# A change to a kernel

A Trainium2 kernel in Tile for eight cores. Each change is traced through the code before it is run; then its result is given, and at the end why.

## The inputs

From the reference program:

~~~python
kernel_name = 'mk_decoder_postln_d1_seqx_r2_634e94'
~~~

The reference program's inputs, by name, type and shape, before any split over the cores:

~~~text
x: bfloat16 [2, 2048, 512]
ctx_1024: bfloat16 [2, 77, 512]
L0_attn_qkv_w: bfloat16 [512, 1536]
L0_attn_qkv_b: bfloat16 [1536]
L0_attn_proj_w: bfloat16 [512, 512]
L0_attn_proj_b: bfloat16 [512]
L0_xattn_Wq: bfloat16 [512, 512]
L0_xattn_Wk: bfloat16 [512, 512]
L0_xattn_Wv: bfloat16 [512, 512]
L0_xattn_Wo: bfloat16 [512, 512]
L0_xattn_bo: bfloat16 [512]
L0_xattn_gx: bfloat16 [512]
L0_xattn_bx: bfloat16 [512]
L0_xattn_gl: bfloat16 [512]
L0_xattn_bl: bfloat16 [512]
L0_ffn_router_w: bfloat16 [8, 512]
L0_ffn_w1: bfloat16 [8, 512, 2048]
L0_ffn_b1: bfloat16 [8, 2048]
L0_ffn_w2: bfloat16 [8, 2048, 512]
L0_ffn_b2: bfloat16 [8, 512]
~~~

## The kernel

This version passes the check below. Parts that the changes do not touch are left out, as marked.

~~~python
import numpy as np
import ml_dtypes
import concourse.bass as bass
import concourse.mybir as mybir
from concourse.kernels.custom_comms.mesh import tile_mesh_allgather_device, tile_mesh_alltoall_device
F32, BF, F16, I32 = mybir.dt.float32, mybir.dt.bfloat16, mybir.dt.float16, mybir.dt.int32
ACT = mybir.ActivationFunctionType
OP = mybir.AluOpType
AX = mybir.AxisListType
SYNC = mybir.DependencyInfo(mybir.DependencyClass.Sync, mybir.DependencyReason.DATA)
GROUPS = [list(range(8))]
ALL = ("core_a", "core_b", "hbm")
EPS = 1e-5
SHIFT = 45.0
W = 516
CAP = 768
NB = CAP // 128
CAPA = 384
NA = CAPA // 128
# ... lines 20 to 28 left out
def kernel(tc, ins, outs):
    nc = tc.nc
    V, S, G, T = nc.vector, nc.scalar, nc.gpsimd, nc.tensor
    out_flat = outs[0][:, :, :].rearrange("b n d -> (b n) d")
    pid = nc.partition_id()
    g = pid % 4
    bt = pid // 4
    bt_v = nc.vector.partition_id() // 4
    def const(arr, name):
# ... lines 38 to 51 stand in the diff
    cfa[:, :, 1:9] = np.arange(8) - 8
    cfa[:, :, 9] = (np.arange(128) // 32) % 2 == 0
    cfa[:, :, 10] = (np.arange(128) // 32) % 2
    cfa[:, :, 11:19] = np.arange(8)
    for core in range(8):
        for r in range(2):
            cfa[core, :, 19 + 32 * r : 35 + 32 * r] = np.arange(16) < r * 8 + core
            cfa[core, :, 35 + 32 * r : 51 + 32 * r] = np.arange(16) == r * 8 + core
    c_cf = const(cfa, "c_cf")
    from contextlib import ExitStack
    with ExitStack() as es:
        P1 = es.enter_context(tc.sbuf_pool(name="p1", bufs=1))
        P2 = es.enter_context(tc.sbuf_pool(name="p2", bufs=2))
        PP = es.enter_context(tc.psum_pool(name="pp", bufs=1))
        DR = es.enter_context(tc.tile_pool(name="dr", bufs=1, space=bass.MemoryType.DRAM))
        xpool = ExitStack()
        PX = xpool.enter_context(tc.sbuf_pool(name="px", bufs=1))
        def ps_m(shape, dt=F32):
            return PP.tile(shape, dt, tag="m", bufs=2, name="ps_m")
        xin = []
        xsh = ins["x"][:, :, :].rearrange("o (q t p) d -> q p (o t) d", q=4, p=128)
        for q in range(4):
            xin.append(PX.tile([128, 4, 512], BF, tag=f"xin{q}", bufs=1, name=f"xin{q}"))
# ... lines 75 to 87 left out
        eid, io8 = cf[:, 0:1], cf[:, 1:9]
# ... lines 89 to 94 left out
        ones = P1.tile([128, 128], BF, name="ones")
# ... lines 96 to 98 left out
        idh = P1.tile([128, 128], F16, name="idh")
# ... lines 100 to 102 left out
        b1 = P1.tile([128, 16], F32, name="b1")
# ... lines 104 to 106 left out
        def qk_bias():
            pt = ps_m([128, 2], BF)
            T.transpose(pt[:], vq[:], idb[0:2, 0:2])
            V.tensor_copy(bqk32[:], pt[:])
        def small_vectors():
            pt = ps_m([128, 68], BF)
# ... lines 113 to 131 left out
        def kmat(name, key):
            t = (PX if name in ("wk", "wv") else P1).tile([128, 4, 512], BF, name=name)
            nc.sync.dma_start(t[:], ins[key][:, :].rearrange("(k p) n -> p k n", p=128))
            return t
        wk, wv = kmat("wk", "L0_xattn_Wk"), kmat("wv", "L0_xattn_Wv")
        wq, wo = kmat("wq", "L0_xattn_Wq"), kmat("wo", "L0_xattn_Wo")
# ... lines 138 to 145 stand in the diff
            p = vv.shape[0]
            y = P2.tile([p, n], F32, name="nt_y" + tag)
            t = P2.tile([p, n], F32, name="nt_t" + tag)
            V.tensor_scalar(y[:].bitcast(I32), vv.bitcast(I32), -0.5, 1597463007.0, op0=OP.mult, op1=OP.add)
            for _ in range(3):
                V.tensor_tensor(t[:], y[:], y[:], op=OP.mult)
                V.scalar_tensor_tensor(t[:], t[:], -0.5, vv, op0=OP.mult, op1=OP.mult)
                V.scalar_tensor_tensor(y[:], t[:], 1.5, y[:], op0=OP.add, op1=OP.mult)
            return y
        def stats(src, p, tag):
            st = P2.tile([p, 6], F32, name="st" + tag)
            mv = P2.tile([p, 2], F32, name="mv" + tag)
# ... lines 158 to 160 left out
        mhalf = P1.tile([128, 2], F32, name="mhalf")
        V.memset(mhalf[:], -0.5)
        def rs_pair(mv, p, tag):
            vv = P2.tile([p, 2], F32, name="vv" + tag)
            rs = P2.tile([p, 2], F32, name="rs" + tag)
# ... lines 166 to 184 left out
        def x_transpose(i, t2):
            pt = ps_m([128, 4, 256], BF)
# ... lines 187 to 209 left out
        class Fill:
            def __init__(self):
                self.q, self.now, self.due, self.pe, self.scale = [], 0, None, True, 1
            def add(self, gen, delay=0, pe=True):
                self.q.append((self.now + delay, pe, gen))
            def step(self, pe=True):
                self.now += 1
                ran = False
                while self.q:
                    start, first_pe, gen = self.q[0]
                    if self.due is None:
                        due, need = start, first_pe
                    else:
                        due, need = self.due, self.pe
                    if self.now < due or (need and not pe):
                        break
# ... lines 226 to 231 stand in the diff
                        self.due = None
                return ran
            def drain(self):
                while self.q:
                    self.step()
        fill, fill2 = Fill(), Fill()
        scores, probs, acc = {}, {}, {}
        chk = P1.tile([128, 96], F32, name="chk")
        def warm(n):
            w = PP.tile([128, 512], F32, tag="s", bufs=2, name="warm")
            for _ in range(n):
                T.matmul(w[:], ones[:], wide[:], start=True, stop=True)
        negmax, sel4 = {}, []
        def row_max(r):
# ... lines 246 to 250 left out
            for qt in range(4):
                for hp in range(2):
                    for h in range(2):
                        r0 = h * 64
                        m2 = P2.tile([128, 2], F32, name="m2")
# ... lines 256 to 263 left out
            pt = ps_m([4, 512], BF)
# ... lines 265 to 278 left out
        def s_exp(r, kc, hp):
            pt = PX.tile([128, 2, 512], BF, name="pt", bufs=6)
# ... lines 281 to 294 left out
        def finish(r):
            o, sm = acc.pop(r)
            if r < 3:
                ob = PX.tile([128, 512], F32, name="ob")
                V.tensor_copy(ob[:], o[:])
            else:
                ob = o
            tr = PX.tile([128, 512], F32, name="tr")
            V.transpose(tr[:], sm[:])
            rq = chk[:, r * 16 : r * 16 + 16]
            V.reciprocal(rq, tr[:].rearrange("p (j i) -> p j i", i=32)[:, :, 0])
            rx = PX.tile([128, 512], F32, name="rx")
            V.tensor_copy(rx[:].rearrange("p (j i) -> p j i", i=32), rq.unsqueeze(2).broadcast_to([128, 16, 32]))
            rc = PX.tile([128, 512], F32, name="rc")
            V.transpose(rc[:], rx[:])
            snd = P2.tile([128, 2, 4, 128], BF, name="snd")
            V.tensor_tensor(snd[:, 0].rearrange("p a b -> p (a b)"), ob[:], rc[:], op=OP.mult)
            V.tensor_copy(snd[:, 1], snd[:, 0])
            return snd[:].rearrange("p b q t -> p (b q) t")
        def attention(on_round):
# ... lines 315 to 319 left out
            for i, (r, kc) in enumerate(seq):
                for hp in range(2):
                    s_exp(r, kc, hp)
                    if hp == 0 and i > 0:
                        av_mm(*seq[i - 1], quiet=not ran)
                        ran = False
                        if kc == 0:
                            on_round(r - 1, finish(r - 1))
                    ran |= fill.step(pe=hp == 0 or i > 13)
                    ran |= fill2.step()
# ... lines 330 to 336 stand in the diff
        xpb = P1.tile([128, 4, 512], F32, name="xpb")
        bob = P1.tile([128, 512], F32, name="bob")
        bqc = P1.tile([128, 4], F32, name="bqc")
        def setup():
            small_vectors()
            mv = stats(ctx[:], 77, "c")
            vv = P2.tile([77, 1], F32, name="vvc")
            V.tensor_scalar(vv[:], mv[:, 1:2], 1.0, EPS, op0=OP.mult, op1=OP.add)
            rsc = P2.tile([77, 1], F32, name="rsc")
            G.tensor_tensor(rsc[:], vv[:], mhalf[0:77, 0:1], op=OP.pow)
            blb = PX.tile([128, 4], BF, name="blb")
# ... lines 348 to 354 left out
            pt = ps_m([128, 4, 128], BF)
# ... lines 356 to 385 left out
            p = ps_m([128, 4])
# ... lines 387 to 391 left out
        evs = P1.tile([128, 4, 8], F32, name="evs")
        agx = DR.tile([4, 8, 128, W], F16, name="agx")
        agf = DR.tile([4, 8, 128, 512], BF, name="agf")
        evo = P1.tile([128, 2], F32, name="evo")
        fins = [P1.tile([128, 512], BF, name=f"fin{r}") for r in range(4)]
# ... lines 397 to 408 stand in the diff
            rs = rs_pair(mv, 128, "a")
            z = P2.tile([128, 512], BF, name="z", bufs=1)
            V.tensor_scalar(z[:], res[:], mv[:, 0:1], rs[:, 1:2], op0=OP.subtract, op1=OP.mult)
# ... lines 412 to 434 stand in the diff
                xmT = []
                for par in range(2):
                    sq = PP.tile([128, 4, 77], F32, tag="s", bufs=2, name="sq")
                    for m in range(4):
                        T.matmul(sq[:, m], QT[64 * par : 64 * par + 64, m], KT[64 * par : 64 * par + 64, m], start=True, stop=True)
                    mq = P2.tile([128, 4], F32, name="mq")
                    V.tensor_reduce(mq[:], sq[:], op=OP.max, axis=AX.X)
                    mn = P2.tile([128, 4], BF, name="mn")
                    V.tensor_scalar(mn[:], mq[:], -1.0, None, op0=OP.mult)
                    st = PP.tile([4, 128], BF, tag="s", bufs=2, name="sqt")
                    T.transpose(st[:], mn[:], idb[:])
                    t = PX.tile([4, 128], BF, name="xmT", bufs=2)
                    V.tensor_copy(t[:], st[:])
                    xmT.append(t)
            for m in range(4):
                for par in range(2):
# ... lines 451 to 460 stand in the diff
                for m in range(4):
                    T.matmul(pa[:, m], pe[:, par, m], Vc[:, 2 * m + par], start=True, stop=True)
# ... lines 463 to 480 stand in the diff
            rs = rs_pair(mv, 128, "b")
            xx = P2.tile([128, W], F16, name="xx")
# ... lines 483 to 495 stand in the diff
            nm = P2.tile([128, 1], F32, name="nm")
            V.tensor_reduce(nm[:], lg[:], op=OP.max, axis=AX.X)
            nn = P2.tile([128, 1], F32, name="nn")
            V.tensor_scalar(nn[:], nm[:], -1.0, None, op0=OP.mult)
            eq = P2.tile([128, 8], F32, name="eq")
            V.tensor_scalar(eq[:], lg[:], nm[:], None, op0=OP.is_ge)
            V.tensor_tensor(eq[:], eq[:], io8, op=OP.mult)
            ev = P2.tile([128, 1], F32, name="ev")
            V.tensor_reduce(ev[:], eq[:], op=OP.min, axis=AX.X)
            V.tensor_scalar(ev[:], ev[:], 8.0, None, op0=OP.add)
# ... lines 506 to 512 stand in the diff
            V.reciprocal(se[:], se[:])
            V.tensor_copy(xx[:, 512:513], se[:])
            V.memset(xx[:, 513:W], 0.0)
            tile_mesh_allgather_device(tc, agx[r], xx[:], "R p f -> S R p f", replica_groups=GROUPS, stream="x")
            if r == 3:
                gelu_ready = P2.tile([1, 1], F32, name="gelu_ready")
# ... lines 519 to 524 stand in the diff
        V.memset(doneF[:], 0.0)
        def ranks(mk, m, n, tag):
            pp = ps_m([128, 2, m, n])
            T.matmul(pp[:, 0], tri, mk[:], start=True, stop=True)
            T.matmul(pp[:, 1], ones[:], mk[:], start=True, stop=True)
            tot = P1.tile([128, m, n + 1], F32, name="tot" + tag)
            V.memset(tot[:], -1.0)
            for i in range(m):
                V.tensor_tensor_scan(tot[:, i, 1 : n + 1], onesf[:, 0:n], pp[:, 1, i], -1.0, op0=OP.mult, op1=OP.add)
# ... lines 534 to 540 stand in the diff
            V.tensor_scalar(posi[:, 1], posi[:, 0], 127, None, op0=OP.bitwise_and)
            lo = P1.tile([128, n], F32, name="lo" + tag)
            V.tensor_copy(lo[:], posi[:, 1])
            lob = P1.tile([128, n], BF, name="lob" + tag)
            V.tensor_copy(lob[:], posi[:, 1])
            hi = P1.tile([128, n], F32, name="hi" + tag)
            V.tensor_tensor(hi[:], pos, lo[:], op=OP.subtract)
            rhs = P1.tile([128, n, nt + 1, nb], BF, name="rhs" + tag)
            for h in range(nb):
# ... lines 550 to 585 stand in the diff
        own = P1.tile([128, 2], I32, name="own")
        def route_early():
            ev2 = evs[:, 0:2].rearrange("p r R -> p (r R)")
            mk = P1.tile([128, 1, 16], BF, name="mka")
            V.tensor_scalar(mk[:, 0], ev2, eid, None, op0=OP.is_equal)
            yield 1
            pos = ranks(mk, 1, 16, "a")
# ... lines 593 to 599 stand in the diff
            e1 = PX.tile([128, 16, 8], BF, name="e1")
            io7 = cf[:, 11:19]
            V.tensor_tensor(e1[:], ev2.unsqueeze(2).broadcast_to([128, 16, 8]), io7.unsqueeze(1).broadcast_to([128, 16, 8]), op=OP.is_equal)
            yield 1
            pq = ps_m([128, 2, 16, 8])
            T.matmul(pq[:, 0], tri, e1[:], start=True, stop=True)
            T.matmul(pq[:, 1], ones[:], e1[:], start=True, stop=True)
            for r in range(2):
                eo = PX.tile([128, 8], F32, name=f"eo{r}")
                V.tensor_scalar(eo[:], io7, evo[:, r : r + 1], None, op0=OP.is_equal)
                m = [cf[:, 19 + 32 * r + 16 * i : 35 + 32 * r + 16 * i].unsqueeze(2).broadcast_to([128, 16, 8]) for i in range(2)]
                t1 = PX.tile([128, 16, 8], F32, name=f"t1{r}")
                V.tensor_tensor(t1[:], pq[:, 1], m[0], op=OP.mult)
                t2 = PX.tile([128, 16, 8], F32, name=f"t2{r}")
                V.tensor_tensor(t2[:], pq[:, 0], m[1], op=OP.mult)
                V.tensor_tensor(t1[:], t1[:], t2[:], op=OP.add)
                V.tensor_tensor(t1[:], t1[:], eo[:].unsqueeze(1).broadcast_to([128, 16, 8]), op=OP.mult)
                q = PX.tile([128, 1], F32, name=f"q{r}")
                V.tensor_reduce(q[:], t1[:].rearrange("p a b -> p (a b)"), op=OP.add, axis=AX.X)
                big = PX.tile([128, 1], F32, name=f"big{r}")
                V.tensor_scalar(big[:], q[:], CAPA + 0.5, 8192.0, op0=OP.is_ge, op1=OP.mult)
                V.scalar_tensor_tensor(q[:], evo[:, r : r + 1], float(CAPA), q[:], op0=OP.mult, op1=OP.add)
# ... lines 622 to 679 stand in the diff
            V.scalar_tensor_tensor(zz[:], py[:], pr[:], xg[:, 0:512], op0=OP.mult, op1=OP.add)
# ... lines 681 to 705 stand in the diff
        def store_round(r):
            yd = PM.tile([128, 8, 512], BF, name="yd", bufs=2)
# ... lines 708 to 720 stand in the diff
                    next(gen)
# ... lines 722 to 729 stand in the diff
                if group:
# ... lines 731 to 736 stand in the diff
            V.tensor_copy(pf[:], oall[:, :, NL + 1 : NL + 1 + NK])
# ... lines 738 to 747 stand in the diff
            V.tensor_reduce(cm[:], fl[:, 0], op=OP.max, axis=AX.X)
            ci = P1.tile([1, 1], I32, name="ci")
            V.tensor_copy(ci[:], cm[:])
            return ci
        def run(gen):
            for _ in gen:
                pass
        def redo_all():
            for r in range(4):
# ... lines 757 to 762 left out
                rcv = P2.tile([128, 8, 128], BF, name="rcv")
                tile_mesh_alltoall_device(tc, rcv[:], finish(r), replica_groups=GROUPS, stream="a")
                run(phase2(r, rcv, safe=True))
# ... lines 766 to 774 stand in the diff
            if r == 0:
                nc.sync.dma_start(w1[:], ins["L0_ffn_w1"][:, :, :].rearrange("o (k p) f -> p (o k) f", p=128))
                nc.sync.dma_start(w2[:], ins["L0_ffn_w2"][:, :, :].rearrange("o (k p) d -> p (o k) d", p=128))
            fill.add(phase2(r, rcv), 7, pe=False)
        NL = 3
        ET = mybir.EngineType
        with tc.manual_schedule(engines={ET.PE, ET.Activation, ET.DVE, ET.Pool}):
            warm(8)
            for t2 in range(2):
                x_transpose(0, t2)
            warm(4)
            qk_bias()
            proj_k(0)
# ... lines 788 to 813 stand in the diff
            with tc.If(code < 2) as few:
                with tc.sbuf_pool(name="pf", bufs=1) as PM:
# ... lines 816 to 822 stand in the diff
                    redo_all()
                with tc.sbuf_pool(name="pg", bufs=1) as PM:
                    redo_moe()
~~~

## The check

Each version is built for the chip and then run in the instruction-level simulator with its race detector on. The run must end, and the outputs must be finite and agree with the reference within bounds. A version can fail by a data race, a semaphore race, a deadlock, NaN or inf, wrong values, a read of memory that it has not written, or a refusal by the build. The simulator fills memory that was never written with NaN and refuses most reads of bytes that still belong to an earlier tile. Tile gives a tile its slot at its first write; tiles of one tag take their slots in the order in which the code first writes them, while other ready work may be reordered; a deadlock over slots is found when the kernel is built.

## Change 1, to the kernel above

~~~diff
--- before.py
+++ after.py
@@ -38,14 +38,12 @@
         return nc.inline_tensor(arr, name=name)
     eye = np.eye(128)
     c_idb = const(eye.astype(ml_dtypes.bfloat16), "c_idb")
-    agblk = np.array([r * 8 + b * 4 + q for b in range(2) for r in range(4) for q in range(4)])
     cba = np.zeros((128, 3, 128), np.float32)
     cba[:, 0] = np.triu(np.ones((128, 128)))
     cba[:, 1] = np.arange(128)[None]
-    cba[:, 2, 0:32] = agblk
+    cba[:, 2, 0:32] = np.arange(32)
     cba[:, 2, 32:64] = np.arange(128)[:, None]
-    cba[:, 2, 64:96] = np.arange(32)
-    cba[:, 2, 96:112] = np.arange(16)
+    cba[:, 2, 64:96] = np.array([b * 16 + r * 4 + q for r in range(4) for b in range(2) for q in range(4)])
     c_cb = const(cba.astype(ml_dtypes.bfloat16), "c_cb")
     cfa = np.zeros((8, 128, 83), np.float32)
     cfa[:, :, 0] = np.arange(8)[:, None]
@@ -138,8 +136,8 @@
         cb = P1.tile([128, 3, 128], BF, name="cb")
         nc.sync.dma_start(cb[:], c_cb[:, :, :])
         tri, io = cb[:, 0], cb[:, 1]
-        tabF = [cb[:, 2, 32 * c : 32 * c + 32] for c in range(3)]
-        tabA = [cb[:, 2, 96:112], cb[:, 2, 32:48]]
+        tabP = cb[:, 2, 0:96].rearrange("p (c n) -> p c n", c=3)
+        tabA = [cb[:, 2, 0:16], cb[:, 2, 32:48]]
         w1 = P1.tile([128, 4, 2048], BF, name="w1")
         w2 = P1.tile([128, 16, 512], BF, name="w2")
         def newton_rsqrt(vv, n, tag):
@@ -226,6 +224,7 @@
                     ran = True
                     try:
                         v = next(gen)
+                        v = v if isinstance(v, int) else v[0]
                         self.due, self.pe = self.now + abs(v) * self.scale, v > 0
                     except StopIteration:
                         self.q.pop(0)
@@ -330,7 +329,8 @@
                     if i + 1 < len(seq):
                         s_mm(*seq[i + 1], hp)
             av_mm(3, 15)
-            on_round(3, finish(3))
+            while fill2.q:
+                fill2.step()
         KT = P1.tile([128, 4, 77], BF, name="KT")
         Vc = P1.tile([77, 8, 65], BF, name="Vc")
         wqs = P1.tile([128, 4, 512], BF, name="wqs")
@@ -397,12 +397,12 @@
         def phase2(r, rcv, safe=False):
             rsel = P2.tile([128, 4, 128], BF, name="rsel")
             V.tensor_copy(rsel[:], rcv[:, bass.ds(bt_v * 4, 4), :])
-            yield 1
+            yield 1, 0.5, 0
             p = ps_m([128, 512])
             for R in range(4):
                 T.matmul(p[:], rsel[:, R], wp[:, R], start=(R == 0), stop=(R == 3))
                 if R == 1:
-                    yield 1
+                    yield 1, 0, 0.55
             res = P2.tile([128, 512], F32, name="res", bufs=1)
             V.tensor_tensor(res[:], p[:], xpb[:, r], op=OP.add)
             mv = stats(res[:], 128, "a")
@@ -412,23 +412,26 @@
             x1 = P2.tile([128, 512], F32, name="x1", bufs=1)
             V.tensor_scalar(x1[:], res[:], mv[:, 0:1], rs[:, 0:1], op0=OP.subtract, op1=OP.mult)
             G.tensor_tensor(x1[:], x1[:], bob[:], op=OP.add)
-            yield 3
+            yield 3, 3.3, 0.55
             pt = ps_m([128, 4, 128], BF)
             for k in range(4):
                 T.transpose(pt[:, k], z[:, k * 128 : (k + 1) * 128], idb[:])
             lT = P2.tile([128, 4, 128], BF, name="lT", bufs=1)
             V.tensor_copy(lT[:], pt[:])
-            yield 2
+            yield 2, 0.6, 0.3
             p = ps_m([128, 4, 128])
             for m in range(4):
                 for k in range(4):
                     T.matmul(p[:, m], wqs[:, k, m * 128 : (m + 1) * 128], lT[:, k], start=(k == 0), stop=(k == 3))
                 if m == 1:
-                    yield 1
+                    yield 1, 0, 0.55
             QT = P2.tile([128, 4, 128], BF, name="QT", bufs=1)
             for m in range(4):
                 V.tensor_scalar(QT[:, m], p[:, m], bqc[:, m : m + 1], None, op0=OP.add)
-            yield 2
+            yield 2, 0.7, 0.55
+            if r == 3 and not safe:
+                ready = P2.tile([1, 1], F32, name="exp_ready")
+                S.activation(ready[:], mhalf[0:1, 0:1], ACT.Exp)
             pe = P2.tile([77, 2, 4, 128], BF, name="pe", bufs=1)
             sx = [ps_m([77, 4, 128]) for _ in range(2)]
             if safe:
@@ -451,10 +454,10 @@
                     T.matmul(sx[par][:, m], KT[64 * par : 64 * par + 64, m], QT[64 * par : 64 * par + 64, m], start=True, stop=not safe)
                     if safe:
                         T.matmul(sx[par][:, m], sel4[0][0:4, m, 0:77], xmT[par][:], start=False, stop=True)
-            yield -1
+            yield -1, 0.1, 0.55
             for par in range(2):
                 S.activation(pe[:, par], sx[par][:], ACT.Exp, scale=0.125)
-            yield 3
+            yield 3, 1.3, 0
             an = P2.tile([128, 4, 2, 64], BF, name="an", bufs=1)
             for par in range(2):
                 pa = ps_m([128, 4, 65])
@@ -463,18 +466,18 @@
                 rx8 = chk[:, 64 + r * 8 + par * 4 : 68 + r * 8 + par * 4]
                 V.reciprocal(rx8, pa[:, :, 64])
                 V.tensor_tensor(an[:, :, par], pa[:, :, 0:64], rx8.unsqueeze(2).broadcast_to([128, 4, 64]), op=OP.mult)
-            yield 2
+            yield 2, 1.1, 0.4
             pt = ps_m([128, 4, 128], BF)
             for m in range(4):
                 T.transpose(pt[:, m], an[:, m].rearrange("p a d -> p (a d)"), idb[:])
             aT = P2.tile([128, 4, 128], BF, name="aT", bufs=1)
             V.tensor_copy(aT[:], pt[:])
-            yield 2
+            yield 2, 0.6, 0.3
             p = ps_m([128, 512])
             for m in range(4):
                 T.matmul(p[:], aT[:, m], wo[:, m], start=(m == 0), stop=(m == 3))
                 if m == 1:
-                    yield 1
+                    yield 1, 0, 0.55
             res2 = P2.tile([128, 512], F32, name="res2", bufs=1)
             V.tensor_tensor(res2[:], p[:], x1[:], op=OP.add)
             mv = stats(res2[:], 128, "b")
@@ -483,13 +486,13 @@
             V.tensor_scalar(xx[:, 0:512], res2[:], mv[:, 0:1], rs[:, 0:1], op0=OP.subtract, op1=OP.mult)
             fin = fins[r]
             V.tensor_scalar(fin[:], res2[:], mv[:, 0:1], rs[:, 1:2], op0=OP.subtract, op1=OP.mult)
-            yield 4
+            yield 4, 3.3, 0.55
             pt = ps_m([128, 4, 128], F16)
             for k in range(4):
                 T.transpose(pt[:, k], xx[:, k * 128 : (k + 1) * 128], idh[:])
             xr = P2.tile([128, 4, 128], F16, name="xr", bufs=1)
             V.tensor_copy(xr[:], pt[:])
-            yield 2
+            yield 2, 0.6, 0.3
             lg = ps_m([128, 8])
             for k in range(4):
                 T.matmul(lg[:], xr[:, k], rw[:, k], start=(k == 0), stop=(k == 3))
@@ -506,7 +509,7 @@
             if r < 2:
                 V.tensor_copy(evo[:, r : r + 1], ev[:])
             tile_mesh_allgather_device(tc, evs[:, r : r + 1].rearrange("p o r -> p r o"), ev[:], "R p f -> S p R f", replica_groups=GROUPS, stream="e")
-            yield -3
+            yield -3, 1.0, 0.1
             el = P2.tile([128, 8], F32, name="el")
             se = P2.tile([128, 1], F32, name="se")
             S.activation(el[:], lg[:], ACT.Exp, bias=nn[:], accum_out=se[:])
@@ -519,6 +522,7 @@
                 S.activation(gelu_ready[:], se[0:1, :], ACT.Gelu)
             if r == 1 and not safe:
                 fill2.add(route_early(), 4)
+                fill2.add(early_slots(), 26)
         onesf = P1.tile([128, 32], F32, name="onesf")
         V.memset(onesf[:], 1.0)
         doneF = P1.tile([128, 32], BF, name="doneF")
@@ -534,7 +538,7 @@
             pos = P1.tile([128, m, n], F32, name="pos" + tag)
             V.tensor_tensor(pos[:], pp[:, 0], tot[:, :, 0:n], op=OP.add)
             return pos
-        def slots(pos, val, n, nb, tab, tag, pool, step):
+        def slots(pos, val, n, nb, tab, tag, pool):
             nt = len(tab)
             posi = P1.tile([128, 2, n], I32, name="posi" + tag)
             V.tensor_copy(posi[:, 0], pos)
@@ -550,36 +554,21 @@
                 V.scalar_tensor_tensor(rhs[:, :, nt, h], hi[:], 128.0 * h, val, op0=OP.is_equal, op1=OP.mult)
             for c in range(nt):
                 V.tensor_tensor(rhs[:, :, c], rhs[:, :, nt], tab[c].unsqueeze(2).broadcast_to([128, n, nb]), op=OP.mult)
-            oh = pool.tile([128, n, 128], BF, tag="xin0" if tag == "a" else "ohb", bufs=1, name="oh" + tag)
-            if step:
-                ip = ps_m([128, nt + 1, nb])
-            for b0 in range(0, n, 8):
-                V.tensor_tensor(oh[:, b0 : b0 + 8], io.unsqueeze(1).broadcast_to([128, 8, 128]), lob[:, b0 : b0 + 8].unsqueeze(2).broadcast_to([128, 8, 128]), op=OP.is_equal)
-                if step:
-                    yield step
-                    for b in range(b0, b0 + 8):
-                        T.matmul(ip[:], oh[:, b], rhs[:, b], start=(b == 0), stop=(b == n - 1))
-            if not step:
-                yield 4
-                ip = ps_m([128, nt + 1, nb])
-                for b in range(n):
-                    T.matmul(ip[:], oh[:, b], rhs[:, b], start=(b == 0), stop=(b == n - 1))
+            oh = pool.tile([128, n, 128], BF, tag="xin0", bufs=1, name="oh" + tag)
+            for b0 in range(0, n, 4):
+                V.tensor_tensor(oh[:, b0 : b0 + 4], io.unsqueeze(1).broadcast_to([128, 4, 128]), lob[:, b0 : b0 + 4].unsqueeze(2).broadcast_to([128, 4, 128]), op=OP.is_equal)
+                yield 1
+            yield 1
+            ip = ps_m([128, nt + 1, nb])
+            for b in range(n):
+                T.matmul(ip[:], oh[:, b], rhs[:, b], start=(b == 0), stop=(b == n - 1))
             ixf = P1.tile([128, nt + 1, nb], F32, name="ixf" + tag)
             V.tensor_copy(ixf[:], ip[:])
             gi = P1.tile([128, nb], F32, name=f"gi{tag}{nb}")
             V.scalar_tensor_tensor(gi[:], ixf[:, 0], 128.0, ixf[:, 1], op0=OP.mult, op1=OP.add)
             gii = P1.tile([128, nb], I32, name=f"gii{tag}{nb}")
             V.tensor_copy(gii[:], gi[:])
-            oii = None
-            if nt == 3:
-                oi = P1.tile([128, nb], F32, name="oi" + tag)
-                V.scalar_tensor_tensor(oi[:], ixf[:, 2], 128.0, ixf[:, 1], op0=OP.mult, op1=OP.add)
-                ep = P1.tile([128, nb], F32, name="ep" + tag)
-                V.tensor_scalar(ep[:], ixf[:, 3], -8192.0, 8192.0, op0=OP.mult, op1=OP.add)
-                V.tensor_tensor(oi[:], oi[:], ep[:], op=OP.add)
-                oii = P1.tile([128, nb + 3], I32, name=f"oii{tag}{nb}")
-                V.tensor_copy(oii[:, 0:nb], oi[:])
-            return gii, oii
+            return gii
         agrows = agx[:].rearrange("r R p w -> (r R p) w")
         agy = DR.tile([8, CAPA, 512], BF, name="agy")
         early = [P1.tile([128, W], F16, name=f"xga{b}") for b in range(NA)]
@@ -593,7 +582,7 @@
             val = P1.tile([128, 16], F32, name="vala")
             V.scalar_tensor_tensor(val[:], pos[:, 0], float(CAPA), mk[:, 0], op0=OP.is_lt, op1=OP.mult)
             V.tensor_copy(doneF[:].rearrange("p (b r g) -> p r b g", b=2, r=4)[:, 0:2], val[:].rearrange("p (r b g) -> p r b g", r=2, b=2))
-            gii, _ = yield from slots(pos[:, 0], val[:], 16, NA, tabA, "a", PX, 0)
+            gii = yield from slots(pos[:, 0], val[:], 16, NA, tabA, "a", PX)
             for b in range(NA):
                 G.indirect_dma_start(early[b][:], None, agrows, bass.IndirectOffsetOnAxis(gii[:, b : b + 1], 0))
             yield 1
@@ -622,58 +611,135 @@
                 V.scalar_tensor_tensor(own[:, r : r + 1], q[:], -1.0, big[:], op0=OP.add, op1=OP.add)
             yield 1
         late = {}
-        NK = 3
-        def route_late(nb):
-            mk = P1.tile([128, 2, 32], BF, name="mkb")
-            V.tensor_scalar(mk[:, 0].rearrange("p (b r g) -> p r b g", b=2, r=4), evs[:].rearrange("p r (b g) -> p r b g", b=2), eid, None, op0=OP.is_equal)
-            V.tensor_tensor(mk[:, 1], mk[:, 0], doneF[:], op=OP.subtract)
-            yield 1
-            pos = ranks(mk, 2, 32, "b")
-            val = P1.tile([128, 32], F32, name="valb")
-            V.scalar_tensor_tensor(val[:], pos[:, 0], float(CAP), mk[:, 1], op0=OP.is_lt, op1=OP.mult)
-            gii, oii = yield from slots(pos[:, 1], val[:], 32, nb, tabF, "b", PM, 1)
-            cnt = P1.tile([128, NK], F32, name="cnt")
-            V.tensor_reduce(cnt[:, 0:1], val[:], op=OP.add, axis=AX.X)
-            t1 = P1.tile([128, 32], F32, name="t1b")
-            V.scalar_tensor_tensor(t1[:], pos[:, 0], float(CAP), doneF[:], op0=OP.is_ge, op1=OP.mult)
+        NK = 4
+        def slot_table(pos, n, tag, pool):
+            posi = pool.tile([128, 2, n], I32, name="posi" + tag)
+            V.tensor_copy(posi[:, 0], pos)
+            V.tensor_scalar(posi[:, 1], posi[:, 0], 127, None, op0=OP.bitwise_and)
+            lob = pool.tile([128, n], BF, name="lob" + tag)
+            V.tensor_copy(lob[:], posi[:, 1])
+            lo = pool.tile([128, n], F32, name="lo" + tag)
+            V.tensor_copy(lo[:], posi[:, 1])
+            hi = pool.tile([128, n], F32, name="hi" + tag)
+            V.tensor_tensor(hi[:], pos, lo[:], op=OP.subtract)
+            return lob, hi
+        def one_hot(oh, lob, b0, b1):
+            V.tensor_tensor(oh[:, b0:b1], io.unsqueeze(1).broadcast_to([128, b1 - b0, 128]), lob[:, b0:b1].unsqueeze(2).broadcast_to([128, b1 - b0, 128]), op=OP.is_equal)
+        def flat(ap):
+            return ap.rearrange("p (b r g) -> p r b g", b=2, r=4)
+        def route_late(nb, pool):
+            tag = f"b{nb}"
+            ev3 = evs[:, 0:3].rearrange("p r R -> p (r R)")
+            mk = pool.tile([128, 32], BF, name="mk" + tag)
+            V.tensor_scalar(mk[:, 0:24], ev3, eid, None, op0=OP.is_equal)
+            mk3 = mk[:, 0:24].rearrange("p (r b g) -> p r b g", r=3, b=2)
+            V.tensor_tensor(mk3, mk3, flat(doneF[:])[:, 0:3], op=OP.subtract)
+            yield 1, 0.2, 0
+            pp = ps_m([128, 2, 24])
+            T.matmul(pp[:, 0], tri, mk[:, 0:24], start=True, stop=True)
+            T.matmul(pp[:, 1], ones[:], mk[:, 0:24], start=True, stop=True)
+            tot = pool.tile([128, 34], F32, name="tot" + tag)
+            V.memset(tot[:, 0:1], -1.0)
+            V.tensor_tensor_scan(tot[:, 1:25], onesf[:, 0:24], pp[:, 1], -1.0, op0=OP.mult, op1=OP.add)
+            pos = pool.tile([128, 32], F32, name="pos" + tag)
+            V.tensor_tensor(pos[:, 0:24], pp[:, 0], tot[:, 0:24], op=OP.add)
+            lob, hi = slot_table(pos[:, 0:24], 24, tag, pool)
+            rhs = pool.tile([128, 32, 4, nb], BF, name="rhs" + tag)
+            for h in range(nb):
+                V.scalar_tensor_tensor(rhs[:, 0:24, 3, h], hi[:], 128.0 * h, mk[:, 0:24], op0=OP.is_equal, op1=OP.mult)
+            for c in range(3):
+                for r in range(3):
+                    V.tensor_tensor(rhs[:, 8 * r : 8 * r + 8, c], rhs[:, 8 * r : 8 * r + 8, 3], tabP[:, c, 8 * r : 8 * r + 8].unsqueeze(2).broadcast_to([128, 8, nb]), op=OP.mult)
+            oh = pool.tile([128, 32, 128], BF, name="oh" + tag)
+            yield 1, 0, 0.1
+            for b0 in range(0, 24, 4):
+                one_hot(oh, lob, b0, b0 + 4)
+                yield -1, 0.55, 0
+            yield "late"
+            m2 = pool.tile([128, 32], BF, name="m2" + tag)
+            V.tensor_scalar(mk[:, 24:32], evs[:, 3], eid, None, op0=OP.is_equal)
+            V.tensor_scalar(flat(m2[:]), evs[:].rearrange("p r (b g) -> p r b g", b=2), eid, None, op0=OP.is_equal)
+            pq = ps_m([128, 2, 40])
+            for i, w in enumerate((tri, ones[:])):
+                T.matmul(pq[:, i, 32:40], w, mk[:, 24:32], start=True, stop=True)
+                T.matmul(pq[:, i, 0:32], w, m2[:], start=True, stop=True)
+            V.tensor_tensor_scan(tot[:, 25:33], onesf[:, 0:8], pq[:, 1, 32:40], tot[:, 24:25], op0=OP.mult, op1=OP.add)
+            V.tensor_tensor(pos[:, 24:32], pq[:, 0, 32:40], tot[:, 24:32], op=OP.add)
+            lobl, hil = slot_table(pos[:, 24:32], 8, "l" + tag, pool)
+            totf = pool.tile([128, 33], F32, name="totf" + tag)
+            V.memset(totf[:, 0:1], -1.0)
+            V.tensor_tensor_scan(totf[:, 1:33], onesf[:], pq[:, 1, 0:32], -1.0, op0=OP.mult, op1=OP.add)
+            posf = pool.tile([128, 32], F32, name="posf" + tag)
+            V.tensor_tensor(posf[:], pq[:, 0, 0:32], totf[:, 0:32], op=OP.add)
+            one_hot(oh[:, 24:32], lobl, 0, 8)
+            kept = pool.tile([128, 32], BF, name="kept" + tag)
+            V.tensor_scalar(kept[:].rearrange("p (r b g) -> p r b g", r=4, b=2), flat(posf[:]), float(CAP), None, op0=OP.is_lt)
+            for h in range(nb):
+                V.scalar_tensor_tensor(rhs[:, 24:32, 3, h], hil[:], 128.0 * h, mk[:, 24:32], op0=OP.is_equal, op1=OP.mult)
+            for c in range(3):
+                V.tensor_tensor(rhs[:, 24:32, c], rhs[:, 24:32, 3], tabP[:, c, 24:32].unsqueeze(2).broadcast_to([128, 8, nb]), op=OP.mult)
+            rk = pool.tile([128, 32, 4 * nb], BF, name="rk" + tag)
+            V.tensor_tensor(rk[:], rhs[:].rearrange("p n c h -> p n (c h)"), kept[:].unsqueeze(2).broadcast_to([128, 32, 4 * nb]), op=OP.mult)
+            ip = ps_m([128, 4, nb])
+            for b in range(32):
+                T.matmul(ip[:].rearrange("p c h -> p (c h)"), oh[:, b], rk[:, b], start=(b == 0), stop=(b == 31))
+            ixf = pool.tile([128, 4, nb], F32, name="ixf" + tag)
+            V.tensor_copy(ixf[:], ip[:])
+            gii = P1.tile([128, nb], I32, name="gii" + tag)
+            V.scalar_tensor_tensor(gii[:], ixf[:, 0], 128.0, ixf[:, 1], op0=OP.mult, op1=OP.add)
+            xgs = []
+            for b in range(nb):
+                xg = pool.tile([128, W], F16, name=f"xgb{b}")
+                xgs.append(xg)
+            for b in range(NL if nb == NL + 1 else nb):
+                G.indirect_dma_start(xgs[b][:], None, agrows, bass.IndirectOffsetOnAxis(gii[:, b : b + 1], 0))
+            oi = pool.tile([128, nb], F32, name="oi" + tag)
+            V.scalar_tensor_tensor(oi[:], ixf[:, 2], 128.0, ixf[:, 1], op0=OP.mult, op1=OP.add)
+            ep = pool.tile([128, nb], F32, name="ep" + tag)
+            V.tensor_scalar(ep[:], ixf[:, 3], -8192.0, 8192.0, op0=OP.mult, op1=OP.add)
+            oii = pool.tile([128, nb + NK], I32, name="oii" + tag)
+            V.tensor_tensor(oii[:, 0:nb], oi[:], ep[:], op=OP.add)
+            cnt = pool.tile([128, NK], F32, name="cnt" + tag)
+            t1 = pool.tile([128, 32], F32, name="t1" + tag)
+            V.tensor_tensor(kept[:], kept[:], mk[:], op=OP.mult)
+            for i in range(2):
+                V.scalar_tensor_tensor(t1[:], pos[:], 128.0 * (NL + i), kept[:], op0=OP.is_ge, op1=OP.mult)
+                V.tensor_reduce(cnt[:, 2 + i : 3 + i], t1[:], op=OP.add, axis=AX.X)
+            V.scalar_tensor_tensor(t1[:], posf[:], float(CAP), doneF[:], op0=OP.is_ge, op1=OP.mult)
             V.tensor_reduce(cnt[:, 1:2], t1[:], op=OP.add, axis=AX.X)
-            t2 = P1.tile([128, 96], F32, name="t2b")
+            t2 = pool.tile([128, 96], F32, name="t2" + tag)
             V.tensor_scalar(t2[:], chk[:], 1e-30, None, op0=OP.is_ge)
             V.scalar_tensor_tensor(t2[:], chk[:], 1e26, t2[:], op0=OP.is_le, op1=OP.mult)
-            V.tensor_reduce(cnt[:, 2:3], t2[:], op=OP.add, axis=AX.X)
+            V.tensor_reduce(cnt[:, 0:1], t2[:], op=OP.add, axis=AX.X)
             V.tensor_copy(oii[:, nb : nb + NK], cnt[:])
-            xgs = []
-            for b in range(nb):
-                xg = PM.tile([128, W], F16, name=f"xgb{b}")
-                xgs.append(xg)
-            for b in range(min(nb, NL) if nb <= NL + 1 else nb):
-                G.indirect_dma_start(xgs[b][:], None, agrows, bass.IndirectOffsetOnAxis(gii[:, b : b + 1], 0))
             oall = P1.tile([128, 8, nb + NK], I32, name=f"oall{nb}")
             tile_mesh_allgather_device(tc, oall[:], oii[:], "R p f -> S p R f", replica_groups=GROUPS, stream="e")
-            late.update(gii=gii, oall=oall, xgs=xgs, pos=pos, val=val)
+            late.update(gii=gii, oall=oall, xgs=xgs)
+            yield 1, 0, 2.0
         def to_slots(xg, mT, j):
             pt = PP.tile([128, 4, 128], F16, tag="s", bufs=2, name="pxt")
             for k in range(4):
                 T.transpose(pt[:, k], xg[:, k * 128 : (k + 1) * 128], idh[:])
             V.tensor_copy(mT[:, :, j * 128 : (j + 1) * 128], pt[:])
-        def ffn_in(mT, hT, n, cut=4):
+        def ffn_in(mT, hT, n, cut):
             for f in range(16):
-                ph = PP.tile([128, n], F32, tag="s", bufs=2, name="ph")
+                if f % 2 == 0:
+                    ph = PP.tile([128, 2, 512], F32, tag="s", bufs=2, name="ph")
                 for k in range(4):
-                    T.matmul(ph[:], w1[:, k, f * 128 : (f + 1) * 128], mT[:, k], start=(k == 0), stop=(k == 3))
+                    T.matmul(ph[:, f % 2, 0:n], w1[:, k, f * 128 : (f + 1) * 128], mT[:, k], start=(k == 0), stop=(k == 3))
                     if k % cut == cut - 1 and k < 3:
-                        yield
-                S.activation(hT[:, f], ph[:], ACT.Gelu, bias=b1[:, f : f + 1])
-                yield
+                        yield cut * n / 1950
+                S.activation(hT[:, f], ph[:, f % 2, 0:n], ACT.Gelu, bias=b1[:, f : f + 1])
+                yield cut * n / 1950
         def ffn_out(hT, j, tag):
             py = PP.tile([128, 512], F32, tag=tag, name="py" + tag)
             T.matmul(py[:], ones[0:1, :], b2[:], start=True, stop=False)
             for f in range(16):
                 T.matmul(py[:], hT[:, f, j * 128 : (j + 1) * 128], w2[:, f], start=False, stop=(f == 15))
                 if f % 2 and f < 15:
-                    yield
+                    yield 0.53
             return py
-        def finish_rows(py, xg, use_pool):
+        def finish_rows(py, xg):
             pr = P2.tile([128, 1], F32, name="pr")
             V.tensor_copy(pr[:], xg[:, 512:513])
             zz = P2.tile([128, 512], F32, name="zz")
@@ -681,25 +747,27 @@
             mv = stats(zz[:], 128, "m")
             vv = P2.tile([128, 1], F32, name="vvm")
             V.tensor_scalar(vv[:], mv[:, 1:2], 1.0, EPS, op0=OP.mult, op1=OP.add)
-            if use_pool:
-                rs = P2.tile([128, 1], F32, name="rsm")
-                G.tensor_tensor(rs[:], vv[:], mhalf[:, 0:1], op=OP.pow)
-            else:
-                rs = newton_rsqrt(vv[:], 1, "m")
-            ro = P2.tile([128, 512], BF, name="ro")
-            V.tensor_scalar(ro[:], zz[:], mv[:, 0:1], rs[:, 0:1], op0=OP.subtract, op1=OP.mult)
-            return ro
-        def moe_early():
-            mT = PM.tile([128, 4, CAPA], F16, name="mTa")
-            for b in range(NA):
-                to_slots(early[b], mT, b)
+            rs = P2.tile([128, 1], F32, name="rsm")
+            G.tensor_tensor(rs[:], vv[:], mhalf[:, 0:1], op=OP.pow)
+            def last():
+                ro = PM.tile([128, 512], BF, name="ro", bufs=3)
+                V.tensor_scalar(ro[:], zz[:], mv[:, 0:1], rs[:, 0:1], op0=OP.subtract, op1=OP.mult)
+                return ro
+            return last
+        deferred = []
+        def moe_early(mT):
             hT = PM.tile([128, 16, CAPA], BF, name="hTa")
-            yield from ffn_in(mT, hT, CAPA, cut=2)
+            yield from ffn_in(mT, hT, CAPA, 2)
             for b in range(NA):
                 py = yield from ffn_out(hT, b, ("o", "sm")[b % 2])
-                ro = finish_rows(py, early[b], True)
+                last = finish_rows(py, early[b])
+                yield 0.53
+                ro = last()
+                deferred.append((b, ro))
+                yield 0
+        def send_early():
+            for b, ro in deferred:
                 tile_mesh_allgather_device(tc, agy[:, b * 128 : (b + 1) * 128], ro[:], "R p f -> S R p f", replica_groups=GROUPS, stream="y")
-                yield
         def collect_early():
             for r in range(2):
                 G.indirect_dma_start(fins[r][:], None, agy[:].rearrange("e s d -> (e s) d"), bass.IndirectOffsetOnAxis(own[:, r : r + 1], 0), bounds_check=8 * CAPA - 1, oob_is_err=False)
@@ -708,13 +776,15 @@
             tile_mesh_allgather_device(tc, yd[:], fins[r][:], "R p f -> S p R f", replica_groups=GROUPS, stream="f")
             for b in range(2):
                 nc.sync.dma_start(out_flat[b * 2048 + r * 512 : b * 2048 + r * 512 + 512, :].rearrange("(g p) d -> p g d", p=128), yd[:, b * 4 : b * 4 + 4])
-        def moe_block(b, group):
+        def block_in(b, pool):
+            mT = pool.tile([128, 4, 128], F16, name="mTb", bufs=2)
+            to_slots(late["xgs"][b], mT, 0)
+            hT = pool.tile([128, 16, 128], BF, name="hTb", bufs=2)
+            yield 0.3
+            yield from ffn_in(mT, hT, 128, 4)
+            return hT
+        def block_out(b, hT, group, pool):
             xg, oall = late["xgs"][b], late["oall"]
-            mT = PM.tile([128, 4, 128], F16, name="mTb", bufs=2)
-            to_slots(xg, mT, 0)
-            hT = PM.tile([128, 16, 128], BF, name="hTb", bufs=2)
-            for _ in ffn_in(mT, hT, 128):
-                pass
             gen = ffn_out(hT, 0, ("o", "sm")[b % 2])
             while True:
                 try:
@@ -722,8 +792,8 @@
                 except StopIteration as e:
                     py = e.value
                     break
-            ro = finish_rows(py, xg, False)
-            yr = PM.tile([128, 8, 512], BF, name="yr", bufs=2)
+            ro = finish_rows(py, xg)()
+            yr = pool.tile([128, 8, 512], BF, name="yr", bufs=2)
             tile_mesh_allgather_device(tc, yr[:], ro[:], "R p f -> S p R f", replica_groups=GROUPS, stream="y")
             for R in range(8):
                 sc = G.indirect_dma_start(out_flat, bass.IndirectOffsetOnAxis(oall[:, R, b : b + 1], 0), yr[:, R], None, bounds_check=4095, oob_is_err=False).ins
@@ -731,6 +801,25 @@
                     if b or R:
                         tc.declare_no_dep(sc, group=group, reason="rows of different slots differ")
                     tc.add_to_no_dep_group(group, sc)
+        def moe_late(blocks, group, pool):
+            nxt, done = None, {}
+            def drive(gen, b, n=None):
+                while n is None or n > 0:
+                    try:
+                        next(gen)
+                    except StopIteration as e:
+                        done[b] = e.value
+                        return
+                    n = None if n is None else n - 1
+            for i, b in enumerate(blocks):
+                gen = nxt or block_in(b, pool)
+                drive(gen, b)
+                if i + 1 < len(blocks):
+                    nxt = block_in(blocks[i + 1], pool)
+                    drive(nxt, blocks[i + 1], 5)
+                block_out(b, done[b], group, pool)
+                if i == 0:
+                    yield
         def redo_code():
             oall = late["oall"]
             pf = P1.tile([128, 8, NK], BF, name="pf")
@@ -738,10 +827,9 @@
             pk = ps_m([128, 8, NK])
             T.matmul(pk[:], ones[:], pf[:], start=True, stop=True)
             fl = P1.tile([1, 4, 8], F32, name="fl")
-            V.tensor_scalar(fl[:, 0], pk[0:1, :, 0], 128.0 * NL, None, op0=OP.is_gt)
-            V.tensor_scalar(fl[:, 1], pk[0:1, :, 0], 128.0 * NL + 128, 2.0, op0=OP.is_gt, op1=OP.mult)
-            V.tensor_scalar(fl[:, 2], pk[0:1, :, 1], 0.0, 2.0, op0=OP.is_gt, op1=OP.mult)
-            V.tensor_scalar(fl[:, 3], pk[0:1, :, 2], 128.0 * 96, 2.0, op0=OP.is_lt, op1=OP.mult)
+            V.tensor_scalar(fl[:, 0], pk[0:1, :, 0], 128.0 * 96, 2.0, op0=OP.is_lt, op1=OP.mult)
+            for i, w in ((1, 2.0), (2, 1.0), (3, 2.0)):
+                V.tensor_scalar(fl[:, i], pk[0:1, :, i], 0.0, w, op0=OP.is_gt, op1=OP.mult)
             V.tensor_tensor(fl[:, 0:2], fl[:, 0:2], fl[:, 2:4], op=OP.add)
             V.tensor_tensor(fl[:, 0], fl[:, 0], fl[:, 1], op=OP.add)
             cm = P1.tile([1, 1], F32, name="cm")
@@ -766,9 +854,22 @@
                 store_round(r)
         def redo_moe():
             V.memset(doneF[:], 0.0)
-            run(route_late(NB))
-            for b in range(NB):
-                moe_block(b, None)
+            run(route_late(NB, PM))
+            run(moe_late(range(NB), None, PM))
+        def merge(crit, work):
+            t = due = 0.0
+            for v in crit:
+                if isinstance(v, str):
+                    continue
+                _, lat, pe = v
+                t += pe
+                due = max(due, t + lat)
+                while t < due:
+                    c = next(work, None)
+                    if c is None:
+                        t = due
+                    else:
+                        t += c
         def on_round(r, snd):
             rcv = P2.tile([128, 8, 128], BF, name="rcv")
             tile_mesh_alltoall_device(tc, rcv[:], snd, replica_groups=GROUPS, stream="a")
@@ -788,26 +889,51 @@
             proj_q(0)
             for i in range(1, 4):
                 fill.add(qkv(i))
+            mTa = P1.tile([128, 4, CAPA], F16, name="mTa")
+            def early_slots():
+                for b in range(NA):
+                    pt = ps_m([128, 4, 128], F16)
+                    for k in range(4):
+                        T.transpose(pt[:, k], early[b][:, k * 128 : (k + 1) * 128], idh[:])
+                    V.tensor_copy(mTa[:, :, b * 128 : (b + 1) * 128], pt[:])
+                    yield 2
             fill.add(later_q(1, 2))
             fill.add(later_q(2, 4), 33)
             fill2.add(setup(), 18)
             attention(on_round)
+            assert not fill2.q
+            rcv = P2.tile([128, 8, 128], BF, name="rcv")
+            tile_mesh_alltoall_device(tc, rcv[:], finish(3), replica_groups=GROUPS, stream="a")
             xpool.close()
             mpool = ExitStack()
             PM = mpool.enter_context(tc.sbuf_pool(name="pm", bufs=1, reuse_waits="tile"))
-            fill.add(route_late(NL + 1))
-            fill.scale = 2
-            assert not fill2.q
-            for _ in moe_early():
-                fill.step()
-            fill.drain()
+            def chain():
+                for _, _, gen in fill.q:
+                    yield from gen
+                late_gen = route_late(NL + 1, PM)
+                for k, v in enumerate(late_gen):
+                    if k == 4:
+                        break
+                    yield v
+                yield 1, 3.0, 0
+                for k, v in enumerate(phase2(3, rcv)):
+                    yield v
+                    if k == 6:
+                        for v in late_gen:
+                            if v == "late":
+                                break
+                            yield v[0], 0, 0
+                send_early()
+                yield 1, 3.0, 0
+                yield from late_gen
+            work = moe_early(mTa)
+            merge(chain(), work)
+            run(work)
             collect_early()
             for r in (2, 3, 0, 1):
                 store_round(r)
-            for b in range(NL):
-                moe_block(b, "scatter")
-                if b == 0:
-                    ci = redo_code()
+            for _ in moe_late(range(NL), "scatter", PM):
+                ci = redo_code()
             mpool.close()
         code = nc.values_load(ci[:], min_val=0, max_val=7)
         with tc.If(code > 0):
@@ -816,7 +942,7 @@
                     xg = PM.tile([128, W], F16, name="xgx")
                     G.indirect_dma_start(xg[:], None, agrows, bass.IndirectOffsetOnAxis(late["gii"][:, NL : NL + 1], 0))
                     late["xgs"][NL] = xg
-                    moe_block(NL, None)
+                    run(moe_late([NL], None, PM))
             with few.Else():
                 with tc.sbuf_pool(name="pa", bufs=1) as PX:
                     PM = PX
~~~

### Trace

1. The hunks in order.
   - Tables: `cba` rows reordered to (r, b, q); `tabF` replaced by `tabP`; `tabA` shifted.
   - `Fill.step` accepts tuples; `attention` ends by draining `fill2`, without round 3.
   - `phase2` yields become tuples (flag, latency, PE time); an Exp warm-up is added for r = 3; `early_slots` is queued in `fill2`.
   - `slots` loses its late path; `oha` is built four columns at a time.
   - `route_late` is split at `yield "late"`, most of its tiles go to `pool` (`gii` and `oall` are in P1), and NK is 4.
   - `ph` becomes [128, 2, 512] under tag "s". `finish_rows` returns `last`; `ro` moves to PM with bufs=3; `deferred` and `send_early` appear.
   - `block_in`, `block_out`, `moe_late`, new `redo_code` flags, `merge`, `chain`, `mTa` in P1.

2. Tables. Does the new order match the rows? `agrows` is (r R p) with R = 4b+g, so block r*8+R is `arange(32)`. The output block b*16 + r*4 + q, listed r, b, q, is in columns 64:96. Columns 32:64 hold p. `tabA` takes 0:16 and 32:48, block and p for two rounds. These agree.

3. `route_late` arithmetic. `mk` is in (r, R) order and `flat(doneF[:])[:, 0:3]` is viewed as r, b, g, so the subtraction lines up. `tot[:, 0:1]` is -1, the scan writes 1:25, and the second scan starts from `tot[:, 24:25]` and writes 25:33. `posf` uses flat order; `kept` converts it back to (r b g). `rk` covers all 32 columns: `rhs` 0:24 is written before "late", 24:32 after. All four `cnt` columns are written before the copy into `oii`. An empty slot gives 0 + 8192, above the scatter bound 4095. This closes.

4. PSUM. `ph` takes 4 KiB, two banks, twice: four banks. "m" [128, 512] F32 takes one bank twice, "o" and "sm" one each: eight in total. With n = 384 each half stays in its own bank. `drive(nxt, ..., 5)` stops after f = 0..3, so both started `ph` pairs are finished before `block_out`. No slot cycle shows here.

5. Generator protocol. Does `merge` ever unpack a bad value? `phase2` yields triples throughout; `route_late` yields triples and "late". `late_gen` yields items 0 and 1, six one-hots (2..7), then item 8 "late". `chain` breaks at k == 4, and the named generator stays open. At k == 6 of `phase2(3)` it takes items 5, 6, 7 and stops at "late". `evs[:, 3]` is read only after `phase2(3)` has ended. This closes.

6. `send_early`. Question: are all three `ro` blocks in `deferred` when it runs? The body is `for b, ro in deferred:` and it is called once, straight after the last yield of `phase2(3)`. Entries come from `deferred.append((b, ro))` in `moe_early`, which up to that call advances only through `next(work, None)` in `merge`. The answer is therefore a count at build time.

7. Size of `work`. `ffn_in` yields `2 * 384 / 1950` = 0.394 twice per f, 32 times. Each block then yields 0.53 seven times in `ffn_out` (f = 1, 3, ..., 13) and once after `finish_rows`; the next call appends. That is 8 quanta of 0.53 per block, 24 for three. The third append needs the call after the 24th.

8. What `phase2(2)` leaves in `fill.q`. `seq` ends at (3, 15) with kc 0..15, and each i steps `fill` twice. At i = 48, 96 steps have run, so `phase2(2)` starts at 103. Its yields fall at 103, 104, 105, 108, 110, 111, 113, 114, 117, 119, 121, 122, 126 and 128; the last step is 128. It stands at the last yield, and resuming it gives `merge` nothing. This assumes earlier entries finish on time; the body of `later_q` is left out. `phase2(1)`, started at 71, ends at 99.

9. The `merge` run. On each triple `t` is at or past `due`, so the work taken is the latency rounded up to whole quanta.
   - `late_gen` 0.2, 0, 0.55, 0.55: 1 + 0 + 2 + 2 = 5 quanta of 0.394.
   - 3.0: 8, making 13.
   - `phase2(3)` 0.5: 2 (15); 0: none; 3.3: 9 (24); 0.6: 2 (26); 0: none; 0.7: 2 (28); 0.1: 1 (29).
   - The remaining one-hots have latency 0: none.
   - 1.3: three more end `ffn_in` (32) at 1.18, then one of 0.53. `ffn_out` count 1.
   - 1.1: 3 (4); 0.6: 2 (6); 0: none; 3.3: 7 (13); 0.6: 2 (15); 1.0: 2 (17).
   
   At `send_early` 17 of 24 quanta are done. Blocks 0 and 1 (8 and 16) are appended; block 2 has run one quantum.

10. Can step 8 rescue it? If `phase2(2)` lags by three to six steps, its 0.6 and 1.0 latencies add 2 + 3 quanta of 0.394, about 2.0, still short of the seven missing 0.53 quanta (3.7). Only a lag of seven or more, bringing in a 3.3 latency, would suffice. The second round's four steps of slack and the third's make that require an overrun of about fifteen steps from the left-out `later_q`.

11. Consequence. The yield of 3.0 after `send_early`, and then `run(work)`, finish block 2 and append its `ro`, but nothing walks `deferred` again. `agy[:, 256:384]` is written on no core. `collect_early` gathers rows by `own` = expert*384 + position. The early part holds 2 x 8 x 128 = 2048 tokens over eight experts, mean 256, so any uneven routing sends some token to position 256 or above, which is under the cap 384 and inside `bounds_check`. Such a row is NaN-filled DRAM, copied into `fins[r]`, then by `store_round` into the output. No redo flag looks at it.

12. Remaining places. `mTa` in P1 is filled by `early_slots`, which the `while fill2.q` loop drains before `work`. `gii` and `oii` are integer outputs of VectorE from exact small values. `redo_code` flags sum to at most 7. `rcv` for round 3 is written by its all-to-all before `phase2(3)` reads it.

13. Weighing. The only fault found is the unsent third early block, fixed by Python counts and so the same on every schedule, subject to the `later_q` length. The forecast is that NaN from never-written `agy` rows reaches the output; the unwritten read is its cause, but a DMA gather only copies the fill, so the finiteness check is expected to speak first.

Verdict before the run: it produces NaN or inf (chance of passing: 27 in 100).

### Result

The version produced NaN or inf.

~~~text
concourse.bass_interp.WorkerFailure: Worker process crashed during simulation: 2 (exit code 1), 3 (exit code 1), 4 (exit code 1), 5 (exit code 1), 6 (exit code 1), 7 (exit code 1), 8 (exit code 1)
Worker 2 raised bass_rust.NonfiniteError: agy_220 has 4608 nan elements, 7.03125% of the runs that the gather moves
(The other workers' errors are in this exception's `raised`, and on stderr.)
~~~

## Trying a fix

Steps 6, 9 and 11 found this: `send_early` runs before block 2 is appended. The message's 4608 NaN elements of `agy_220` are nine 512-wide rows, 9/128 = 7.03125% of one gather. A repair must send whatever is appended later, without sending blocks 0 and 1 twice.

~~~diff
--- before.py
+++ after.py
@@ -767,5 +767,6 @@
                 yield 0
         def send_early():
-            for b, ro in deferred:
+            while deferred:
+                b, ro = deferred.pop(0)
                 tile_mesh_allgather_device(tc, agy[:, b * 128 : (b + 1) * 128], ro[:], "R p f -> S R p f", replica_groups=GROUPS, stream="y")
         def collect_early():
@@ -930,4 +931,5 @@
             merge(chain(), work)
             run(work)
+            send_early()
             collect_early()
             for r in (2, 3, 0, 1):
~~~

Each block is now popped when sent, and the second call, after `run(work)`, sends the rest before `collect_early` reads `agy`. Three sends on stream "y" come out whatever the counts, equally on every core. `ro` has three buffers, so no slot is reused. The risk is a race or a wrong value in the new late route or the merged order, which the NaN stopped the run from reaching; the printed arithmetic there closes. Chance of passing: 82 in 100.

The patched version passed the check.

The pass bears out that sending the remainder cures the fault; the patched version was not run on a chip. The late route stands before `collect_early` in the code, so "which the NaN stopped the run from reaching" holds at most for its later part. Nor is it true for the whole kernel that "no slot is reused": the three early blocks take one `ro` slot each, but `moe_late` calls `finish_rows` with the same `PM`, so its blocks take those slots again, and Tile makes them wait for the early sends. By the printed counts the third block's send comes after the late route's own exchange. `moe_early` could instead send directly once the first flush is past.

## Why change 1 failed

The rule is the code's: a row must be sent before it is gathered, and the setup's NaN fill exposes the breach. Before the change `moe_early` sent each block right after `finish_rows`, and its loop ran until the generator ended, so no block could be left out. A chip would be harmed too, though not run there: the code issues no send for that block, so those output rows would carry whatever bytes DRAM held.

The trace in hindsight. The forecast of NaN was right, by the right cause. Steps 6 to 9 decided it, and their counts hold when redone: 24 quanta of 0.53 needed, 17 done.

The NaN did not travel through `fins[r]` and `store_round` to the output, as steps 11 and 13 expected. The message stops at `agy_220`, in the gather itself: the simulator checks the runs that a gather moves, where step 13 held that "a DMA gather only copies the fill".

Steps 8 and 10 rested on the left-out body of `later_q`. The result settles what mattered: a lag large enough to rescue the flush would have sent all three blocks and left no NaN in `agy`. A lag can only add quanta to the 17, so blocks 0 and 1 were sent in any case. The patched version passed with no second fault to mend.

To carry over. When a change collects results in a Python list that one interleaved generator fills and another flushes, count by hand how many entries exist at the flush, and check that something flushes what is left after the filler has run out.
